# A change to a kernel

A Trainium2 kernel in raw Bass. Each change is traced through the code before it is run; then its result is given, and at the end why.

## The inputs

The reference program's inputs, by name, type and shape:

~~~text
L0_attn_x: float32 [1, 4096, 256]
L0_attn_w_in_local: float32 [768, 256]
L0_attn_b_in_local: float32 [768]
L0_attn_w_out_local: float32 [256, 256]
L0_attn_b_out_local: float32 [256]
L0_attn_w_in_global: float32 [768, 256]
L0_attn_b_in_global: float32 [768]
L0_attn_w_out_global: float32 [256, 256]
L0_attn_b_out_global: float32 [256]
L0_ffn_gate_weight: float32 [32, 256]
L0_ffn_e_score_correction_bias: float32 [32]
L0_ffn_experts_gate_up: float32 [32, 256, 256]
L0_ffn_experts_down: float32 [32, 256, 128]
L0_ffn_shared_gate_w: float32 [256, 256]
L0_ffn_shared_up_w: float32 [256, 256]
L0_ffn_shared_down_w: float32 [256, 256]
~~~

## The kernel

This version passes the check below. Parts that the changes do not touch are left out, as marked.

~~~python
from contextlib import ExitStack
import numpy as np
import concourse.bass as bass
from concourse import mybir
F32 = mybir.dt.float32
I32 = mybir.dt.int32
U32 = mybir.dt.uint32
ALU = mybir.AluOpType
ACT = mybir.ActivationFunctionType
X_AXIS = mybir.AxisListType.X
P = 128
D = 256
KC = D // P
T = 4096
NT = T // P
E = 32
I = 128
# ... lines 18 to 21 left out
TOPG = 4
SCALE = 2.5
HALF = 0.5
SEG = 64
NSEG = T // SEG
HL, HDL = 8, 32
HG, HDG = 4, 64
# ... lines 29 to 36 stand in the diff
def positive(eng, sem, value):
    if isinstance(value, int) and value <= 0:
        return
    eng.wait_ge(sem, value)
def by_pairs(eng, n, body):
    body(0, 0)
    body(1, 1)
    with eng.Fori(1, n // 2) as pair:
        body(pair * 2, 0)
        body(pair * 2 + 1, 1)
def visits(i, r, n, per):
    return per * (i // n) if isinstance(i, int) else i * (per // n) - (per // n) * r
def exists(i):
    return not isinstance(i, int) or 0 <= i < NT
def pair_exists(p):
    return not isinstance(p, int) or 0 <= p < NT // 2
def pairs_by_two(eng, body, last):
    body(0, 0)
    body(1, 1)
    with eng.Fori(1, NT // 4 - 1) as g:
        body(g * 2, 0)
        body(g * 2 + 1, 1)
    for p in range(NT // 2 - 2, last):
        body(p, p % 2)
class Steps:
    def __init__(self, eng, sem):
        self.eng, self.sem, self.base, self.n = eng, sem, 0, 0
    def rebase(self, base):
        self.base, self.n = base, 0
    def did(self, ins):
        ins.then_inc(self.sem, 1)
        self.n += 1
    def sync(self):
        self.eng.wait_ge(self.sem, self.base + self.n)
    def then(self, ins):
        self.did(ins)
        self.sync()
    def then_alone(self, ins, passed):
        self.then(ins)
        self.eng.sem_inc(passed, 1)
def build(nc, x_in, gate_t, gate_bias, wgu_in, wdn_in, wsg_in, wsu_in, wsd_in,
          wi_l, bi_l, wo_l, bo_l, wi_g, bi_g, wo_g, bo_g, out):
    ctx = ExitStack()
    with ctx:
        def sb(name, shape, dt=F32):
# ... lines 82 to 88 stand in the diff
        wdn = sb("wdn", [P, E * D])
        wsgu = sb("wsgu", [P, KC, 2 * SI])
        wsd = sb("wsd", [P, SI // P, D])
        wgate = sb("wgate", [P, KC, E])
        wil = sb("wil", [P, KC, 3 * D])
        wol = sb("wol", [P, KC, D])
# ... lines 95 to 100 left out
        ident = sb("ident", [P, P])
        ones = sb("ones", [P, P])
        before = sb("before", [P, P])
        seg_mean = sb("seg_mean", [P, 4, 8])
        iota_e = sb("iota_e", [P, E])
        iota_cap = sb("iota_cap", [P, E])
        iota_thr = sb("iota_thr", [P, E])
        iota_blk = sb("iota_blk", [P, 2])
        tok6 = sb("tok6", [P, NT])
        magic = sb("magic", [P, 1])
        padt = sb("padt", [P, ROW])
# ... lines 112 to 135 left out
        cw = sb("cw", [P, 2, E])
        csum = sb("csum", [P, 3, 2])
        slot = sb("slot", [P, 2, E])
        base = sb("base", [P, E])
        idx = sb("idx", [P, 4, 8], I32)
        tbl = sb("tbl", [P, 6, E])
# ... lines 142 to 148 stand in the diff
        sg = sb("sg", [P, 2, I])
        hb = sb("hb", [P, 2, I])
        hbt = sb("hbt", [P, 2, I])
        yb = sb("yb", [P, 4, D])
        picked = sb("picked", [P, 2, E])
        wcol = sb("wcol", [P, 4])
        dcol = sb("dcol", [P, 4])
        didx = sb("didx", [P, 4], I32)
        ans = sb("ans", [P, 2, TOPK * D])
        HALF_ANS = TOPK // 2 * D
        red = [[sb("red", [P, D])[:], hb[:].rearrange("p j i -> p (j i)")],
               [sg[:].rearrange("p j i -> p (j i)"), xbt[:, 0, :]]]
        xn = yb
        xs = yb
        ssg = sb("ssg", [P, 2, SI])
        hsh = sb("hsh", [P, 2, SI])
# ... lines 165 to 170 stand in the diff
            v = flat[:, at[0]:at[0] + n]
            at[0] += n
            if len(shape) == 2:
                v = v.rearrange("p (a b) -> p a b", a=shape[0])
            return v
        xn2 = share(D)
# ... lines 177 to 182 left out
        means = flat[:, TOPK * D * 2 - 2 * 4 * D:]
# ... lines 184 to 188 left out
        rden = sb("rden", [P, HL])
        selt = sb("selt", [NSEG, P])
        glob = sb("glob", [NSEG, D])
        bvb = hsh[:].rearrange("p j s -> p (j s)")[:, 0:2 * KC * NSEG].rearrange("p (k s) -> p k s", k=2 * KC)
        ps = ctx.enter_context(nc.psum_tensor("ps", [P, 8, 512], F32))
        ld_x = [sem(f"ld_x{k}") for k in range(3)]
# ... lines 195 to 200 stand in the diff
        ppassed = sem("pool_passed")
        pstep = sem("pool_step")
        block = ctx.enter_context(nc.Block())
        class RouteSems:
            def __init__(self, n):
                s = lambda name: sem(f"{name}_{n}")
                self.xn = s("rt_xn")
                self.xt = s("rt_xt")
                self.xts = s("rt_xts")
                self.store = [s("rt_store0"), s("rt_store1")]
                self.lg = s("rt_lg")
                self.ex = s("rt_ex")
# ... lines 213 to 219 stand in the diff
                self.scat = [s(f"rt_scat{q}") for q in range(4)]
        class ExpertSems:
            def __init__(self, n):
                self.n = n
                s = lambda name: sem(f"{name}_{n}")
# ... lines 225 to 231 stand in the diff
                self.pick = s("ex_pick")
                self.gu = s("ex_gu")
                self.sg = s("ex_sg")
                self.h = s("ex_h")
                self.ht = s("ex_ht")
                self.hts = s("ex_hts")
# ... lines 238 to 241 left out
        class CombineSems:
            def __init__(self, n):
                s = lambda name: sem(f"{name}_{n}")
                self.ans = [[s(f"cb_ans{half}_{j}") for j in range(2)] for half in range(2)]
# ... lines 246 to 254 left out
        R = [RouteSems(n) for n in range(2)]
        X = [ExpertSems(n) for n in range(2)]
# ... lines 257 to 274 left out
        a_ex = sem("at_ex")
        a_pr = sem("at_prob")
        a_pt = sem("at_pt")
        a_pts = sem("at_pts")
        a_o = sem("at_o")
        a_ots = sem("at_ots")
# ... lines 281 to 287 stand in the diff
            for k in range(3):
                sp.dma_start(xres[:, X_PIECES[k]:X_PIECES[k + 1], :],
                             x_tiles[:, X_PIECES[k]:X_PIECES[k + 1], :]).then_inc(ld_x[k], 16)
                if k == 0:
                    sp.dma_start(wgate[:], gate_t.rearrange("(c p) e -> p c e", p=P)).then_inc(ld_gate, 16)
                    sp.dma_start(gbias[:], gate_bias.rearrange("(a e) -> a e", a=1).to_broadcast([P, E])
                                 ).then_inc(ld_gate, 16)
        def load_dense(sp):
            sp.dma_start(wsgu[:, :, 0:SI], wsg_in.rearrange("(c p) s -> p c s", p=P)).then_inc(ld_small, 16)
            sp.dma_start(wsgu[:, :, SI:2 * SI], wsu_in.rearrange("(c p) s -> p c s", p=P)).then_inc(ld_small, 16)
            sp.dma_start(wsd[:], wsd_in.rearrange("(c p) d -> p c d", p=P)).then_inc(ld_small, 16)
            for dst, src in ((wil, wi_l), (wol, wo_l), (wig, wi_g), (wog, wo_g)):
                sp.dma_start(dst[:], src.rearrange("(c p) d -> p c d", p=P)).then_inc(ld_small, 16)
            with nc.allow_non_contiguous_dma(reason="biases to partitions, once"):
                sp.dma_start(bil[:], bi_l.rearrange("(c p) -> p c", p=P)).then_inc(ld_small, 16)
                sp.dma_start(big[:], bi_g.rearrange("(c p) -> p c", p=P)).then_inc(ld_small, 16)
# ... lines 304 to 313 stand in the diff
                part = bass.ds(p * (4 * I), 4 * I)
                sp.dma_start(wgu[:, c, part], wgu_in[c][:, part]).then_inc(ld_exp, 16)
        def sp_route(sp, s, more=None):
            def store(i, j):
                sp.wait_ge(s.xts, i + 1)
                sp.dma_start(xnt_dram[bass.ds(i, 1)].rearrange("a p d -> (a p) d"),
                             xnt[:, j, :]).then_inc(s.store[j], 16)
            def pair(p):
                for j in range(2):
                    store(p * 2 + j, j)
                if more:
                    more(p)
# ... lines 326 to 347 stand in the diff
                    sp.dma_start(blk[:, q, :], rows_dram[bass.ds(first, P), :]).then_inc(s.ld[q], 16)
            body(0, True)
            with sp.Fori(1, NB // 4) as g:
                body(g, False)
        def sp_combine(sp, x, s, r, last):
            for q in range(4):
# ... lines 354 to 357 left out
            def load_tokens(i, q):
                sp.dma_start(xs[:, q, :], xnt_dram[bass.ds(i, 1)].rearrange("a p d -> (a p) d")
                             ).then_inc(s.xs[q], 16)
            def load_answers(i, j):
                for half in range(2):
                    positive(sp, s.red[half], i - 1)
                    part = slice(half * HALF_ANS, (half + 1) * HALF_ANS)
                    sp.dma_start(ans[:, j, part], ans_v[bass.ds(i, 1)][:, :, part].rearrange("a p d -> (a p) d")
                                 ).then_inc(s.ans[half][j], 16)
# ... lines 367 to 370 left out
            with sp.Fori(0, NT // 4 - 1) as g:
# ... lines 372 to 378 left out
        def make_consts(pool):
            st = Steps(pool, pstep)
            st.did(pool.memset(ones[:], 1.0))
            st.did(pool.memset(sel[:, 2, :], 0.0))
            st.did(pool.memset(padt[:, 0:COL_DEST], 0.0))
            st.did(pool.memset(padt[:, COL_DEST:ROW], float(NOWHERE)))
            st.did(pool.memset(prob[:], 0.0))
            st.did(pool.memset(seg_mean[:], 0.0))
            st.sync()
            pool.affine_select(out=ident[:], in_=ones[:], compare_op=ALU.is_equal, fill=0.0, base=0,
                               pattern=[[-1, P]], channel_multiplier=1).then_inc(consts, 1)
            pool.affine_select(out=before[:], in_=ones[:], compare_op=ALU.is_gt, fill=0.0, base=0,
                               pattern=[[1, P]], channel_multiplier=-1).then_inc(consts, 1)
            for q in range(4):
                for g in range(2):
                    st.then(pool.memset(seg_mean[g * SEG:(g + 1) * SEG, q, 2 * q + g:2 * q + g + 1], 1.0 / SEG))
            pool.sem_inc(consts, 1)
            def iota(dst, pattern, first, mul):
# ... lines 397 to 403 stand in the diff
            iota(magic[:], [[0, 1]], MAGIC, 0)
        N_CONST = 9
        def pool_route(pool, s):
            def body(g, q0):
                p = g * 2 + q0 // 2
                pool.wait_ge(s.slots, p + 1)
                pool.wait_ge(s.rx, p + 1)
                pool.sem_inc(s.take, 1)
                for q in (q0, q0 + 1):
                    for k in range(TOPK):
                        pool.indirect_dma_start(
                            out=rows_dram, out_offset=bass.IndirectOffsetOnAxis(ap=idx[:, q, k:k + 1], axis=0),
                            in_=rows[:, q, :], in_offset=None).then_inc(s.scat[q], 16)
            with pool.Fori(0, NT // 4) as g:
                body(g, 0)
                body(g, 2)
        def pool_experts(pool, s):
            with pool.Fori(0, NB // 4) as g:
                for q in range(4):
                    pool.wait_ge(s.y, g * 4 + (q + 1))
                    pool.sem_inc(s.take, 1)
                    pool.indirect_dma_start(
                        out=answers_dram, out_offset=bass.IndirectOffsetOnAxis(ap=didx[:, q:q + 1], axis=0),
                        in_=yb[:, q, :], in_offset=None, bounds_check=T * TOPK - 1,
                        oob_is_err=False).then_inc(s.scat[q], 16)
        def pool_combine(pool, s):
            def body(i, j):
                for half in range(2):
                    pool.wait_ge(s.red[half], i + 1)
                    if half == 1:
                        pool.wait_ge(s.part, i * 2 + 1)
                    pool.sem_inc(ppassed, 1)
                    pool.tensor_tensor(xtile(i), xtile(i), red[half][j], ALU.add).then_inc(s.part, 1)
# ... lines 437 to 442 left out
        def mm(out_, lhs, rhs, start=True, stop=True):
            return nc.tensor.matmul(out_, lhs, rhs, start=start, stop=stop)
        def pe_route_t(pe, s, i, q):
            pe.wait_ge(s.xn, i + 1)
            positive(pe, s.xts, i)
            for c in range(KC):
                m = pe.transpose(ps[:, RT, c * P:(c + 1) * P], xn[:, q, c * P:(c + 1) * P], ident[:])
            m.then_inc(s.xt, 1)
        def pe_route_lg(pe, s, i, q):
            pe.wait_ge(s.xts, i + 1)
            j = q % 2
            for c in range(KC):
                m = mm(ps[:, RT, LG0 + j * E:LG0 + (j + 1) * E], xnt[:, j, c * P:(c + 1) * P], wgate[:, c, :],
# ... lines 456 to 458 left out
        def pe_route_rk(pe, s, p, bank):
            pe.wait_ge(s.sel, p + 1)
            rk = lambda k, n: ps[:, bank, RK0 + k * E:RK0 + (k + n) * E]
            mm(rk(0, 3), before[:], sel[:], stop=False)
            mm(rk(1, 2), ones[:], sel[:, 0:1, :].to_broadcast([P, 2, E]), start=False, stop=False)
            mm(rk(2, 1), ones[:], sel[:, 1, :], start=False).then_inc(s.rk, 1)
        def pe_route(pe, s):
# ... lines 466 to 472 left out
            def body(p, k):
                transposed(p + 1, 1 - k)
                positive(pe, s.rkr, p)
                pe_route_rk(pe, s, p, VO)
            transposed(0, 0)
            pairs_by_two(pe, body, NT // 2)
        def pe_table(pe, s):
# ... lines 480 to 485 stand in the diff
            now = [pe.alloc_register(f"expert_now{j}_{s.n}") for j in range(2)]
            old = [pe.alloc_register(f"expert_old{j}_{s.n}") for j in range(2)]
            pe.wait_ge(s.tab, 1)
            pe.wait_ge(ld_exp, 16 * 3 * (NT // 2))
            pe.reg_load(now[0], itab[0:1, 0:1])
            pe.reg_mov(now[1], 0)
            pe.reg_mov(old[0], 0)
            pe.reg_mov(old[1], 0)
            def tx(n, q):
                pe.wait_ge(s.ld[q], 16 * (n // 4 + 1) if isinstance(n, int) else n * 4 + (16 - 4 * q))
                for c in range(KC):
                    m = pe.transpose(ps[:, TX + q % 2, c * P:(c + 1) * P], blk[:, q, c * P:(c + 1) * P], ident[:])
                m.then_inc(s.tx, 1)
            def step(n, q, first=False, m=None):
                j = q % 2
                if m is None or n < NB:
                    e = pe.snap(now[j], min_val=0, max_val=E - 1)
                    pe.wait_ge(s.xt, n + 1)
                    for c in range(KC):
                        g = mm(ps[:, GU + j, 0:2 * I], xbt[:, j, c * P:(c + 1) * P],
                               wgu[:, c, bass.ds(e * (2 * I), 2 * I)], start=(c == 0), stop=(c == KC - 1))
                    g.then_inc(s.gu, 1)
                if m is None or n + 1 < NB:
                    pe.reg_mov(old[1 - j], now[1 - j])
                    pe.reg_load(now[1 - j], itab[0:1, bass.ds(n + 1, 1)])
                elif n + 1 == NB:
                    pe.reg_mov(old[1 - j], now[1 - j])
                if m is None or n >= 2:
                    e2 = pe.snap(old[j], min_val=0, max_val=E - 1)
                    if m is not None and n >= NB:
                        e2 = pe.snap(old[j] if n == NB else old[j], min_val=0, max_val=E - 1)
                    pe.wait_ge(s.hts, n - 1)
                    positive(pe, s.y, n - 3)
                    mm(ps[:, DN + j, 0:D], hbt[:, j, :], wdn[:, bass.ds(e2 * D, D)]).then_inc(s.d, 1)
                if m is None or 1 <= n < NB + 1:
                    pe.wait_ge(s.h, n)
                    pe.transpose(ps[:, HT + 1 - j, 0:P], hb[:, 1 - j, :], ident[:]).then_inc(s.ht, 1)
# ... lines 523 to 527 left out
        def pe_experts_run(pe, s):
# ... lines 529 to 531 left out
            with pe.Fori(1, NB // 4 - 1) as g:
# ... lines 533 to 536 left out
        def pe_combine(pe, s):
            def gate_up(i, q):
                pe.wait_ge(s.xs[q], 16 * (i // 4 + 1) if isinstance(i, int) else i * 4 + (16 - 4 * q))
                for k in range(4):
                    for c in range(KC):
                        m = mm(ps[:, q % 2, k * P:(k + 1) * P], wsgu[:, c, k * P:(k + 1) * P],
                               xs[:, q, c * P:(c + 1) * P], start=(c == 0), stop=(c == KC - 1))
                m.then_inc(s.gu, 1)
            def down(i, q):
# ... lines 546 to 548 left out
                for c in range(SI // P):
                    m = mm(ps[:, 2 + q, 0:D], hsh[:, j, c * P:(c + 1) * P], wsd[:, c, :],
# ... lines 551 to 556 left out
            with pe.Fori(1, NT // 4) as g:
# ... lines 558 to 561 left out
        def pe_means(pe):
            out_ = ps[:].rearrange("p b n -> p (b n)")
            with pe.Fori(0, NT // 4) as g:
                for q in range(4):
                    pe.wait_ge(m_xn, g * 4 + (q + 1))
                    pe.sem_inc(m_passed, 1)
                    mm(out_[0:8, bass.ds(g * D, D)], seg_mean[:, q, :], rows[:, q, 0:D],
                       start=(q == 0), stop=(q == 3)).then_inc(m_mm, 1)
            pe.wait_ge(m_sb, 2)
            for c in range(KC):
                for g in range(NT // 4):
                    m = pe.transpose(ps[:, 4, c * NSEG + 8 * g:c * NSEG + 8 * (g + 1)],
                                     means[0:8, g * D + c * P:g * D + (c + 1) * P], ident[0:8, 0:8])
            m.then_inc(m_t, 1)
        def pe_global(pe):
            pe.wait_ge(g_v, 1)
            xg = lambda c: xn2t[:, c * NSEG:(c + 1) * NSEG]
            for m_ in range(4):
                for c in range(KC):
                    m = mm(ps[:, 1, m_ * NSEG:(m_ + 1) * NSEG], wig[:, c, m_ * P:(m_ + 1) * P], xg(c),
                           start=(c == 0), stop=(c == KC - 1))
            m.then_inc(g_p, 1)
            for c in range(KC):
                m = mm(ps[0:NSEG, 2, 0:D], xg(c), wig[:, c, 2 * D:3 * D], start=(c == 0), stop=(c == KC - 1))
            m.then_inc(g_p, 1)
            pe.wait_ge(g_v, 2)
            for h in range(HG):
                r, c = HDG * (h % 2), h // 2
                m = mm(ps[0:NSEG, 3 + h % 2, c * NSEG:(c + 1) * NSEG], qkt[r:r + HDG, c, 0:NSEG],
# ... lines 591 to 593 left out
            for h in range(HG):
                m = pe.transpose(ps[0:NSEG, 5, h * NSEG:(h + 1) * NSEG], ssub[0:NSEG, h, :],
                                 ident[0:NSEG, 0:NSEG])
            m.then_inc(g_p, 1)
            pe.wait_ge(g_v, 4)
            for h in range(HG):
                m = mm(ps[0:NSEG, 6, h * HDG:(h + 1) * HDG], pt[0:NSEG, h, 0:NSEG],
# ... lines 601 to 603 left out
            for c in range(KC):
                m = pe.transpose(ps[:, 7, c * NSEG:(c + 1) * NSEG], red[0][0][0:NSEG, c * P:(c + 1) * P],
                                 ident[0:NSEG, 0:NSEG])
            m.then_inc(g_p, 1)
            pe.wait_ge(g_v, 6)
            for c in range(KC):
                mm(ps[0:NSEG, 0, 0:D], ot[:, c * NSEG:(c + 1) * NSEG], wog[:, c, :], start=(c == 0), stop=False)
                mm(ps[0:NSEG, 0, 0:D], bvb[:, c, :], wol[:, c, :], start=False, stop=False)
                m = mm(ps[0:NSEG, 0, 0:D], bvb[:, KC + c, :], wog[:, c, :], start=False, stop=(c == KC - 1))
            m.then_inc(g_p, 1)
        def pe_qk(pe, i):
            pe.wait_ge(a_xts, i + 1)
            positive(pe, a_pts, i - 1)
            for q in range(4):
                for c in range(KC):
                    m = mm(ps[:, QK, q * P:(q + 1) * P], wil[:, c, q * P:(q + 1) * P],
                           xn2t[:, c * P:(c + 1) * P], start=(c == 0), stop=(c == KC - 1))
            m.then_inc(a_qk, 1)
        def pe_v(pe, i):
            positive(pe, a_vs, i)
            for c in range(KC):
                m = mm(ps[:, VO, 0:D], xn2t[:, c * P:(c + 1) * P], wil[:, c, 2 * D:3 * D],
                       start=(c == 0), stop=(c == KC - 1))
            m.then_inc(a_v, 1)
        def pe_t2(pe, i):
# ... lines 629 to 631 left out
            for c in range(KC):
                m = pe.transpose(ps[:, T2, AFTER_S + c * P:AFTER_S + (c + 1) * P],
                                 xn2[:, c * P:(c + 1) * P], ident[:])
            m.then_inc(a_xt, 1)
        def pe_out(pe, i):
            pe.wait_ge(a_ots, i + 1)
            for c in range(KC):
                mm(ps[:, OUT, D:2 * D], ot[:, c * P:(c + 1) * P], wol[:, c, :],
                   start=(c == 0), stop=False)
            pe.wait_ge(a_sel, i + 1)
            mm(ps[:, OUT, D:2 * D], selt[:], glob[:], start=False, stop=True).then_inc(a_out, 1)
        def pe_mix(pe, i, j):
            pe.wait_ge(a_pts, i + 1)
            pe.wait_ge(a_vs, i + 1)
            for c in range(KC):
                for r in range(4):
                    h = 4 * c + r
                    m = mm(ps[HDL * r:HDL * (r + 1), HD, c * P:(c + 1) * P],
                           vv[:, j, h * HDL:(h + 1) * HDL], pt[:, h, :])
            m.then_inc(a_o, 1)
        def pe_attend(pe, i, j, between):
# ... lines 653 to 658 left out
            for c in range(2):
                for g in range(2):
                    for r in range(4):
                        a, b = HDL * r, SEG * g
                        m = mm(ps[b:b + SEG, r, c * SEG:(c + 1) * SEG], qkt[a:a + HDL, c, b:b + SEG],
# ... lines 664 to 683 left out
            for h in range(HL):
                m = pe.transpose(ps[:, QK + h // 4, (h % 4) * P:(h % 4 + 1) * P], prob[:, h, :], ident[:])
            m.then_inc(a_pt, 1)
            turn("last")
        def pe_pass_b(pe, s):
            def body(p, k):
                def first():
# ... lines 691 to 693 left out
                def ranks():
                    if pair_exists(p - 2):
                        pe.wait_ge(a_ex, min(p * 2 + 2, NT) if isinstance(p, int) else p * 2 + 2)
# ... lines 697 to 706 left out
                if pair_exists(p - 1):
                    odd["after v"] = first
                    odd["last"] = lambda: pe_route_lg(pe, s, p * 2 - 1, 2 * (1 - k) + 1)
                if pair_exists(p - 3):
                    pe.wait_ge(s.rkr, p - 2)
# ... lines 712 to 714 left out
                else:
# ... lines 716 to 719 left out
                    if pair_exists(p - 1):
                        first()
                        second()
                        odd["last"]()
# ... lines 724 to 754 left out
        def act_experts(act, s):
# ... lines 756 to 776 left out
            with act.Fori(2, NB // 2 - 1) as pair:
# ... lines 778 to 787 left out
        def act_global(act):
# ... lines 789 to 793 left out
            act.activation(ssub[0:NSEG, 0:HG, :], ssub[0:NSEG, HG:2 * HG, :], ACT.Exp,
                           scale=float(HDG) ** -0.5).then_inc(g_a, 1)
# ... lines 796 to 806 left out
        def act_heads(act, i):
# ... lines 808 to 810 left out
            act.copy(selt[:].rearrange("s (g t) -> s g t", g=2),
                     ident[0:NSEG, bass.ds(i * 2, 2)].unsqueeze(2).to_broadcast([NSEG, 2, SEG])
# ... lines 813 to 821 left out
        def act_attend(act, i, j, between):
# ... lines 823 to 827 left out
            turn("first")
# ... lines 829 to 831 left out
            for h in range(HL):
                r, c = h % 4, h // 4
                a = act.activation(ssub[:, h, :], ps[:, r, c * SEG:(c + 1) * SEG], ACT.Exp,
                                   bias=nmax[:, h:h + 1], scale=float(HDL) ** -0.5,
                                   accum_out=psum_[:, h:h + 1])
# ... lines 837 to 843 left out
            turn("last")
        def act_pass_b(act, s):
            def body(p, k):
                even, odd = {}, {}
                if pair_exists(p - 2):
                    even["first"] = lambda: act_route_ex(act, s, p - 2)
                if pair_exists(p - 1):
                    odd["after v"] = lambda: act_route_xt(act, s, p * 2 - 2, 2 * (1 - k))
                def last():
# ... lines 853 to 856 left out
                odd["last"] = last
# ... lines 858 to 873 left out
        def inverse_root(st, var, y, a, b, steps=3):
            v = nc.vector
            st.then(v.tensor_scalar(a, var, EPS, None, ALU.add))
            st.then(v.tensor_scalar(b.bitcast(I32), a.bitcast(I32), 1, None, ALU.arith_shift_right))
            st.then(v.tensor_scalar(y.bitcast(I32), b.bitcast(I32), -1.0, float(MAGIC), ALU.mult, ALU.add))
            newton(st, y, a, b, steps)
        def newton(st, y, a, b, steps):
            v = nc.vector
            for _ in range(steps):
                st.then(v.tensor_tensor(b, y, y, ALU.mult))
                st.then(v.scalar_tensor_tensor(out=b, in0=b, scalar=-0.5, in1=a, op0=ALU.mult, op1=ALU.mult))
                st.then(v.scalar_tensor_tensor(out=y, in0=b, scalar=1.5, in1=y, op0=ALU.add, op1=ALU.mult))
        def tile_stats(v, st, i):
            st.then_alone(v.bn_stats(stats[:], xres[:, bass.ds(i, 1), :].rearrange("p a d -> p (a d)")), vpassed)
            st.then(v.bn_aggr(mv1[:], stats[:]))
        def xtile(i):
            return xres[:, bass.ds(i, 1), :].rearrange("p a d -> p (a d)")
        def mean_of(i):
            return mv[:, bass.ds(i, 1), 0:1].rearrange("p a b -> p (a b)")
        def v_statistics(v, st, i, n, steps=3):
            st.sync()
            v.sem_inc(vpassed, 1)
            for t in range(n):
                st.did(v.bn_stats(stats4[:, t, :], xtile(i + t)))
            st.sync()
            v.sem_inc(vpassed, 1)
            for t in range(n):
                st.did(v.bn_aggr(mv4[:, t, :], stats4[:, t, :]))
# ... lines 902 to 904 left out
        def v_norm(v, s, p, k, at):
            positive(v, s.xt, p * 2 - 2)
            positive(v, s.rx, p - 1)
            for t in range(2):
                v.tensor_scalar(xn[:, 2 * k + t, :], xtile(p * 2 + t), mv4[:, at + t, 0:1],
                                rstd4[:, at + t:at + t + 1], ALU.subtract, ALU.mult).then_inc(s.xn, 1)
        def v_route_groups(v, st, s, p):
            def both(f):
                st.sync()
                v.sem_inc(vpassed, 1)
                for t in range(2):
                    st.did(f(t))
            v.wait_ge(s.ex, p + 1)
            st.then(v.tensor_scalar(ex[:], ex[:], 1.0, None, ALU.add))
            st.then(v.reciprocal(sc[:], ex[:]))
            st.then(v.tensor_tensor(sfc[:], sc[:], gbias[:].unsqueeze(1).to_broadcast([P, 2, E]), ALU.add))
            st.did(v.tensor_reduce(gmax[:], sfc[:].rearrange("p t (g e) -> p t g e", g=NG), X_AXIS, ALU.max))
# ... lines 922 to 924 left out
            st.then(v.tensor_tensor(
                og[:], gi8[:, :, 0:TOPG].unsqueeze(3).to_broadcast([P, 2, TOPG, NG]),
                iota_e[:, 0:NG].unsqueeze(1).unsqueeze(1).to_broadcast([P, 2, TOPG, NG]), ALU.is_equal))
            st.then(v.tensor_reduce(gkeep[:], og[:].rearrange("p t k g -> p t g k"), X_AXIS, ALU.add))
            st.did(v.tensor_tensor(msk[:].rearrange("p t (g e) -> p t g e", g=NG),
                                   sfc[:].rearrange("p t (g e) -> p t g e", g=NG),
                                   gkeep[:].unsqueeze(3).to_broadcast([P, 2, NG, GS]), ALU.mult))
        def v_route_six(v, st, s, p):
            def both(f):
                st.sync()
                v.sem_inc(vpassed, 1)
                for t in range(2):
                    st.did(f(t))
            both(lambda t: v.max(out=t8[:, t, :], in_=msk[:, t, :]))
            both(lambda t: v.max_index(out=ti8[:, t, :], in_max=t8[:, t, :], in_values=msk[:, t, :]))
            st.sync()
            st.then(v.tensor_tensor(
                oh[:], ti8[:, :, 0:TOPK].unsqueeze(3).to_broadcast([P, 2, TOPK, E]),
                iota_e[:].unsqueeze(1).unsqueeze(1).to_broadcast([P, 2, TOPK, E]), ALU.is_equal))
# ... lines 944 to 956 stand in the diff
            st.did(v.tensor_tensor(cw[:], sc[:], sel[:, 0:2, :], ALU.mult))
            for t in range(2):
                st.did(v.tensor_tensor_scan(nth[:, t, :], ones[:, 0:E], sel[:, t, :], 0.0, ALU.mult, ALU.add))
            st.sync()
            for q in (2 * k, 2 * k + 1):
                positive(v, s.scat[q], visits(p, k, 2, 16 * TOPK))
            st.did(v.tensor_reduce(csum[:, 0, :], cw[:], X_AXIS, ALU.add))
            for t in range(2):
                st.did(v.tensor_scalar(rows[:, 2 * k + t, COL_DEST:ROW], nth[:, t, :],
                                       tok6[:, bass.ds(p * 2 + t, 1)], None, ALU.add))
            st.sync()
            st.then(v.tensor_scalar(csum[:, 1, :], csum[:, 0, :], 1e-20, None, ALU.add))
            st.then(v.reciprocal(csum[:, 2, :], csum[:, 1, :]))
            st.did(v.scalar_tensor_tensor(out=rows[:, two, COL_W:COL_W + E], in0=cw[:], scalar=SCALE * HALF,
                                          in1=csum[:, 2, :].unsqueeze(2).to_broadcast([P, 2, E]),
                                          op0=ALU.mult, op1=ALU.mult))
        def v_route_slots(v, st, s, p, k):
            v.wait_ge(s.rkr, p + 1)
            st.then(v.tensor_tensor(ohs[:], oh[:], slot[:].unsqueeze(2).to_broadcast([P, 2, TOPK, E]), ALU.mult))
            with nc.allow_low_precision(reason="one whole number and zeros"):
                v.tensor_reduce(idx[:, 2 * k:2 * k + 2, 0:TOPK], ohs[:], X_AXIS, ALU.add).then_inc(s.slots, 1)
        def v_pairs(v, st, body, last, steps):
            body(0, 0)
            body(1, 1)
            start = st.base + st.n
            with v.Fori(1, NT // 4 - 1) as g:
# ... lines 983 to 987 left out
            for p in range(NT // 2 - 2, last):
                body(p, p % 2)
        ROUTE_STEPS = 27
        def v_route(v, st, s):
            st.then(v.tensor_copy(base[:], iota_cap[:]))
# ... lines 993 to 995 left out
            def body(p, k):
# ... lines 997 to 1003 left out
                if isinstance(p, int) and p < 2:
# ... lines 1005 to 1012 left out
        def v_table(v, st, r, s):
            cnt, nb, cum = tbl[:, 0, :], tbl[:, 1, :], tbl[:, 2, :]
            st.then(v.tensor_tensor(cnt, base[:], iota_cap[:], ALU.subtract))
            st.then(v.tensor_tensor(cmp_[:], cnt.unsqueeze(2).to_broadcast([P, E, E]),
                                    iota_thr[:].unsqueeze(1).to_broadcast([P, E, E]), ALU.is_gt))
            st.then(v.tensor_reduce(nb, cmp_[:], X_AXIS, ALU.add))
            st.then(v.tensor_tensor_scan(cum, ones[:, 0:E], nb, 0.0, ALU.mult, ALU.add))
# ... lines 1020 to 1025 stand in the diff
                st.then(v.tensor_reduce(scol, start, X_AXIS, ALU.max))
                st.then(v.tensor_tensor(fcol, iota_blk[:, h:h + 1], scol, ALU.subtract))
# ... lines 1028 to 1040 stand in the diff
            start = st.base + st.n
            st.rebase(start)
            def pick(n, q):
                v.wait_ge(s.ld[q], 16 * (n // 4 + 1) if isinstance(n, int) else n * 4 + (16 - 4 * q))
                positive(v, s.pick, n * 2)
                positive(v, s.h, n - 3)
                for k, (col, out_) in enumerate(((COL_W, wcol), (COL_DEST, dcol))):
                    v.scalar_tensor_tensor(
                        out=picked[:, k, :], in0=iota_e[:], scalar=etab[:, bass.ds(n, 1)],
                        in1=blk[:, q, col:col + E], op0=ALU.is_equal, op1=ALU.mult,
                        accum_out=out_[:, q:q + 1]).then_inc(s.pick, 1)
            def step(n, q, m=None):
                j = q % 2
                if m is None or n < NB:
                    v.wait_ge(s.sg, n + 1)
                    positive(v, s.ht, n - 1)
                    v.wait_ge(s.pick, n * 2 + 2)
                    v.scalar_tensor_tensor(out=hb[:, j, :], in0=ps[:, GU + j, I:2 * I],
                                           scalar=wcol[:, q:q + 1], in1=sg[:, j, :],
                                           op0=ALU.mult, op1=ALU.mult).then_inc(s.h, 1)
                if m is None or n >= 2:
# ... lines 1062 to 1068 stand in the diff
                if m is None or n + 2 < NB:
                    pick(n + 2, (q + 2) % 4)
            pick(0, 0)
            pick(1, 1)
            for n in range(4):
                step(n, n % 4, m=0)
            one = 1
            with v.Fori(1, NB // 4 - 1) as g:
# ... lines 1077 to 1082 left out
        def v_combine(v, st, s, last):
            def hidden(i, j):
                v.wait_ge(s.sg, i + 1)
                positive(v, s.d, i - 1)
                v.tensor_tensor(hsh[:, j, :], ssg[:, j, :], ps[:, j, SI:2 * SI], ALU.mult).then_inc(s.h, 1)
            def stats_of(i):
# ... lines 1089 to 1091 left out
                st.did(v.bn_stats(stats[:], xtile(i)))
            def finish_stats(i, q):
                st.did(v.bn_aggr(mv4[:, q, :], stats[:]))
                if q == 3:
                    st.sync()
                    st.did(v.tensor_copy(mv[:, bass.ds(i - 3, 4), :], mv4[:]))
            def final(i, q):
                v.wait_ge(s.part, i * 2 + 2)
                v.wait_ge(s.d, i + 1)
                v.scalar_tensor_tensor(out=xtile(i), in0=ps[:, 2 + q, 0:D], scalar=HALF, in1=xtile(i),
                                       op0=ALU.mult, op1=ALU.add).then_inc(s.sum, 1)
            def body(i, q):
# ... lines 1104 to 1106 left out
                stats_now = not last and exists(i - 2)
                if stats_now:
                    stats_of(i - 2)
                for half in range(2):
                    v.wait_ge(s.ans[half][j], 16 + visits(i, j, 2, 16))
                    positive(v, s.part, i * 2 - 3 + half)
                    part = ans[:, j, half * HALF_ANS:(half + 1) * HALF_ANS]
                    v.tensor_reduce(red[half][j], part.rearrange("p (k d) -> p d k", k=TOPK // 2),
                                    X_AXIS, ALU.add).then_inc(s.red[half], 1)
# ... lines 1116 to 1124 left out
            start = st.base + st.n
            four = 0 if last else 2 * 4 + 1
            with v.Fori(1, NT // 4 - 1) as g:
# ... lines 1128 to 1135 left out
            if not last:
# ... lines 1137 to 1141 left out
        def v_means(v, st):
            st.sync()
            inverse_root(st, mv[:, :, 1], rstd[:], newt[:, 0, :], newt[:, 1, :])
            def body(i, q):
                positive(v, m_mm, i - 3)
                v.tensor_scalar(rows[:, q, 0:D], xtile(i), mean_of(i), rstd[:, bass.ds(i, 1)],
                                ALU.subtract, ALU.mult).then_inc(m_xn, 1)
            for q in range(4):
                body(q, q)
            with v.Fori(1, NT // 4) as g:
                for q in range(4):
                    body(g * 4 + q, q)
        def v_global(v, st):
            v.wait_ge(m_mm, NT)
            v.tensor_copy(means[0:8, 0:4 * D].rearrange("p (b n) -> p b n", b=2), ps[0:8, 0:2, :]).then_inc(m_sb, 1)
            for k, b in enumerate((bil, big)):
                for c in range(KC):
                    st.did(v.tensor_copy(bvb[:, k * KC + c, :],
# ... lines 1160 to 1164 left out
            v.tensor_tensor(qkt[:, :, 0:NSEG], ps[:, 1, 0:4 * NSEG].rearrange("p (m t) -> p m t", m=4),
                            big[:, 0:4].unsqueeze(2).to_broadcast([P, 4, NSEG]), ALU.add).then_inc(g_v, 1)
# ... lines 1167 to 1170 left out
            v.tensor_tensor(ssub[0:NSEG, HG:2 * HG, :].rearrange("p (c r) k -> p r c k", c=2), sview,
                            mview.unsqueeze(3).to_broadcast([NSEG, 2, 2, NSEG]), ALU.subtract).then_inc(g_v, 1)
            v.wait_ge(g_a, 2)
            st.then(v.tensor_reduce(smax[0:NSEG, 0:HG], ssub[0:NSEG, 0:HG, :], X_AXIS, ALU.add))
# ... lines 1175 to 1179 left out
            v.tensor_tensor(red[0][0][0:NSEG, :].rearrange("p (h d) -> p h d", h=HG),
                            ps[0:NSEG, 6, 0:D].rearrange("p (h d) -> p h d", h=HG),
                            rden[0:NSEG, 0:HG].unsqueeze(2).to_broadcast([NSEG, HG, HDG]),
                            ALU.mult).then_inc(g_v, 1)
# ... lines 1184 to 1186 left out
            st.then(v.tensor_tensor(glob[:], ps[0:NSEG, 0, 0:D], bout[0:NSEG, 0, :], ALU.add))
            v.tensor_tensor(glob[:], glob[:], bout[0:NSEG, 1, :], ALU.add).then_inc(g_v, 1)
        def v_xn2(v, i):
            positive(v, a_xt, i)
            v.tensor_scalar(xn2, xtile(i), mean_of(i), rstd[:, bass.ds(i, 1)],
                            ALU.subtract, ALU.mult).then_inc(a_xn, 1)
        def v_out(v, i):
            v.wait_ge(a_out, i + 1)
            v.tensor_tensor(xtile(i), ps[:, OUT, D:2 * D], xtile(i), ALU.add).then_inc(a_x2, 1)
        def v_attend(v, st, i, between):
# ... lines 1197 to 1203 left out
            v.tensor_scalar(nmax[:], smax[:], -float(HDL) ** -0.5, None, ALU.mult).then_inc(a_max, 1)
# ... lines 1205 to 1210 left out
            for g in range(2):
                rows_ = slice(g * SEG, (g + 1) * SEG)
                m = v.tensor_tensor(prob[rows_, :, rows_], ssub[rows_, :, :],
                                    rden[rows_, :].unsqueeze(2).to_broadcast([SEG, HL, SEG]), ALU.mult)
# ... lines 1215 to 1218 left out
            turn("last")
        def v_pass_b(v, st, s):
            def body(p, k):
# ... lines 1222 to 1229 left out
                if pair_exists(p - 1):
                    even["last"] = statistics
                if pair_exists(p - 2):
# ... lines 1233 to 1237 left out
                    odd["last"] = slots
# ... lines 1239 to 1257 left out
            st.then(v.tensor_copy(base[:], iota_cap[:]))
# ... lines 1259 to 1262 left out
        out_tiles = out.rearrange("b (n p) d -> p (b n) d", p=P)
        @block.sync
        def _(sp):
            load_inputs(sp)
            def more(p):
                if isinstance(p, int):
# ... lines 1269 to 1279 stand in the diff
        def _(pool):
            make_consts(pool)
            pool_route(pool, R[0])
            pool_experts(pool, X[0])
            pool_combine(pool, C[0])
            pool_route(pool, R[1])
            pool_experts(pool, X[1])
            pool_combine(pool, C[1])
        @block.tensor
        def _(pe):
            pe.wait_ge(consts, N_CONST)
            pe.wait_ge(ld_gate, 32)
            pe_route(pe, R[0])
            pe.wait_ge(ld_small, N_SMALL)
            pe_table(pe, X[0])
            pe_experts_run(pe, X[0])
# ... lines 1296 to 1298 left out
            pe.wait_ge(g_v, 7)
            pe_pass_b(pe, R[1])
            pe_table(pe, X[1])
            pe_experts_run(pe, X[1])
            pe_combine(pe, C[1])
        @block.scalar
# ... lines 1305 to 1318 stand in the diff
                n = NT // 4
                act.wait_ge(C[1].sum, (k + 1) * n)
                act.dma_start(out_tiles[:, k * n:(k + 1) * n, :],
                              xres[:, k * n:(k + 1) * n, :]).then_inc(C[1].out, 16)
            act.wait_ge(C[1].out, 64)
        @block.vector
        def _(v):
            st = Steps(v, vstep)
            v.wait_ge(consts, N_CONST)
            v_route(v, st, R[0])
            v_table(v, st, R[0], X[0])
            v_experts(v, st, X[0])
            v_combine(v, st, C[0], False)
            v_means(v, st)
            v.wait_ge(ld_small, N_SMALL)
            v_global(v, st)
            v_pass_b(v, st, R[1])
            v_table(v, st, R[1], X[1])
            v_experts(v, st, X[1])
            v_combine(v, st, C[1], True)
def kernel(L0_attn_x, L0_attn_w_in_local, L0_attn_b_in_local, L0_attn_w_out_local, L0_attn_b_out_local,
# ... lines 1340 to 1345 left out
    arrays = {
        "in_x": c(L0_attn_x),
        "in_gate": c(np.asarray(L0_ffn_gate_weight).T),
# ... lines 1349 to 1351 left out
        "in_shared_gate": c(np.asarray(L0_ffn_shared_gate_w).T),
        "in_shared_up": c(np.asarray(L0_ffn_shared_up_w).T),
        "in_shared_down": c(np.asarray(L0_ffn_shared_down_w).T),
        "in_wi_local": c(np.asarray(L0_attn_w_in_local).T),
        "in_bi_local": c(L0_attn_b_in_local),
        "in_wo_local": c(np.asarray(L0_attn_w_out_local).T),
        "in_bo_local": c(L0_attn_b_out_local),
        "in_wi_global": c(np.asarray(L0_attn_w_in_global).T),
        "in_bi_global": c(L0_attn_b_in_global),
        "in_wo_global": c(np.asarray(L0_attn_w_out_global).T),
# ... lines 1362 to 1364 left out
    args = [nc.dram_tensor(n, a.shape, F32, kind="ExternalInput").ap() for n, a in arrays.items()]
    args.append(nc.dram_tensor("out", L0_attn_x.shape, F32, kind="ExternalOutput").ap())
# ... lines 1367 to 1369 left out
~~~

## The check

Each version is built for the chip and then run in the instruction-level simulator with its race detector on. The run must end, and the outputs must be finite and agree with the reference within bounds. A version can fail by a data race, a semaphore race, a deadlock, NaN or inf, wrong values, a read of memory that it has not written, or a refusal by the build. The simulator fills memory that was never written with NaN and refuses most reads of bytes that still belong to an earlier tile.

## Change 1, to the kernel above

~~~diff
--- before.py
+++ after.py
@@ -29,8 +29,7 @@
 EPS = 1e-5
 ROW = D + 2 * E
 COL_W, COL_DEST = D, D + E
-CAP = T + P
-DUMMY = E * CAP
+CAP = P + T
 NOWHERE = 2 * T * TOPK
 NB = 224
 MAGIC = 0x5F3759DF
@@ -82,7 +81,7 @@
             return ctx.enter_context(nc.sbuf_tensor(name, shape, dt))
         def sem(name):
             return ctx.enter_context(nc.semaphore(name))
-        rows_dram = nc.dram_tensor("dispatch_rows", [DUMMY + P, ROW], F32).ap()
+        rows_dram = nc.dram_tensor("dispatch_rows", [E * CAP, ROW], F32).ap()
         answers_dram = nc.dram_tensor("answers", [T * TOPK, D], F32).ap()
         xnt_dram = nc.dram_tensor("normed_transposed", [NT, P, D], F32).ap()
         wgu = sb("wgu", [P, KC, E * 2 * I])
@@ -142,7 +141,6 @@
         tcol = sb("tcol", [P, 12])
         etab = sb("etab", [P, 2 * P])
         itab = sb("itab", [1, 4 * P], I32)
-        ptab = sb("ptab", [1, E], I32)
         blk = sb("blk", [P, 4, ROW])
         rows = blk
         xbt = sb("xbt", [P, 2, D])
@@ -165,6 +163,8 @@
         diag = ssg[:].rearrange("p j (a b) -> p (j a) b", a=2)
         flat = ans[:].rearrange("p j n -> p (j n)")
         cmp_ = flat[:, 0:E * E].rearrange("p (e j) -> p e j", e=E)
+        diag_twice = flat[:, E * E:E * E + 2 * P].rearrange("p (h b) -> p h b", h=2)
+        skip = flat[:, E * E + 2 * P:E * E + 4 * P]
         at = [0]
         def share(*shape):
             n = int(np.prod(shape))
@@ -195,6 +195,7 @@
         ld_gate = sem("ld_gate")
         ld_small = sem("ld_small")
         ld_exp = sem("ld_exp")
+        padded = sem("padded")
         consts = sem("consts")
         vstep = sem("vector_step")
         vpassed = sem("vector_passed")
@@ -213,7 +214,6 @@
                 self.sel = s("rt_sel")
                 self.rk = s("rt_rk")
                 self.rkr = s("rt_rkr")
-                self.ends = s("rt_ends")
                 self.rx = s("rt_rx")
                 self.slots = s("rt_slots")
                 self.take = s("rt_take")
@@ -225,7 +225,6 @@
                 self.cnt = s("tb_diag")
                 self.bc = s("tb_bc")
                 self.tab = s("tb_tab")
-                self.pad = [s("tb_pad_sp"), s("tb_pad_act")]
                 self.ld = [s(f"ex_ld{q}") for q in range(4)]
                 self.tx = s("ex_tx")
                 self.xt = s("ex_xt")
@@ -281,7 +280,7 @@
         a_sel = sem("at_sel")
         a_out = sem("at_out")
         a_x2 = sem("at_x2")
-        N_SMALL = 16 * 12
+        N_SMALL = 16 * 11
         X_PIECES = (0, 4, 8, NT)
         def load_inputs(sp):
             x_tiles = x_in.rearrange("b (n p) d -> p (b n) d", p=P)
@@ -304,10 +303,12 @@
             for k, b in enumerate((bo_l, bo_g)):
                 sp.dma_start(bout[:, k, :], b.rearrange("(a d) -> a d", a=1).to_broadcast([P, D])
                              ).then_inc(ld_small, 16)
-            sp.wait_ge(consts, N_CONST)
-            sp.dma_start(rows_dram[DUMMY:DUMMY + P, :], padt[:]).then_inc(ld_small, 16)
         def load_experts(sp, p):
             assert E == NT
+            if isinstance(p, int):
+                sp.wait_ge(consts, N_CONST)
+            for k in range(2):
+                sp.dma_start(rows_dram[bass.ds(p * (2 * CAP) + k * CAP, P), :], padt[:]).then_inc(padded, 16)
             sp.dma_start(wdn[:, bass.ds(p * (2 * D), 2 * D)], wdn_in[:, bass.ds(p * (2 * D), 2 * D)]
                          ).then_inc(ld_exp, 16)
             for c in range(KC):
@@ -326,22 +327,16 @@
             pair(0)
             with sp.Fori(1, NT // 2) as p:
                 pair(p)
-        def pad_experts(eng, r, s, half):
-            eng.wait_ge(r.ends, 1)
-            with eng.Fori(0, E // 2) as k:
-                first = eng.value_load(ptab[0:1, bass.ds(k * 2 + half, 1)], min_val=0, max_val=DUMMY - P)
-                eng.dma_start(rows_dram[bass.ds(first, P), :], padt[:]).then_inc(s.pad[half], 16)
         def sp_experts(sp, r, s):
             sp.wait_ge(s.tab, 1)
             for q in range(4):
                 sp.wait_ge(r.scat[q], 16 * TOPK * (NT // 4))
-            for j in range(2):
-                sp.wait_ge(s.pad[j], 16 * (E // 2))
+            sp.wait_ge(padded, 16 * E)
             sp.wait_ge(ld_small, N_SMALL)
             def body(g, peeled):
                 for q in range(4):
                     n = g * 4 + q
-                    first = sp.value_load(itab[0:1, bass.ds(n + 2 * P, 1)], min_val=0, max_val=DUMMY)
+                    first = sp.value_load(itab[0:1, bass.ds(n + 2 * P, 1)], min_val=0, max_val=E * CAP - P)
                     if not peeled:
                         sp.wait_ge(s.tx, n - 3)
                         sp.wait_ge(s.pick, n * 2 - 6)
@@ -397,7 +392,7 @@
                 pool.iota(dst, pattern=pattern, base=first, channel_multiplier=mul,
                           allow_small_or_imprecise_dtypes=True).then_inc(consts, 1)
             iota(iota_e[:], [[1, E]], 0, 0)
-            iota(iota_cap[:], [[CAP, E]], 0, 0)
+            iota(iota_cap[:], [[CAP, E]], P, 0)
             iota(iota_thr[:], [[P, E]], 0, 0)
             iota(iota_blk[:], [[P, 2]], 0, 1)
             iota(tok6[:], [[TOPK * P, NT]], -1, TOPK)
@@ -480,6 +475,8 @@
             pe.wait_ge(s.cnt, 1)
             for k in range(4):
                 m = mm(ps[:, 0, k * P:(k + 1) * P], ones[:], diag[:, k, :])
+            for h in range(2):
+                m = mm(ps[:, 1, h * P:(h + 1) * P], ones[:], diag_twice[:, h, :])
             m.then_inc(s.bc, 1)
         TX, GU, HT, DN = 0, 2, 4, 6
         def pe_experts(pe, s):
@@ -944,13 +941,9 @@
             v.tensor_reduce(sel[:, 0:2, :], oh[:].rearrange("p t k e -> p t e k"), X_AXIS, ALU.add).then_inc(s.sel, 1)
         def v_route_ranks(v, st, s, p, bank):
             v.wait_ge(s.rk, p + 1)
-            last = isinstance(p, int) and p == NT // 2 - 1
             st.then(v.tensor_tensor(slot[:], ps[:, bank, RK0:RK0 + 2 * E].rearrange("p (t e) -> p t e", t=2),
                                     base[:].unsqueeze(1).to_broadcast([P, 2, E]), ALU.add))
             v.tensor_tensor(base[:], ps[:, bank, RK0 + 2 * E:RK0 + 3 * E], base[:], ALU.add).then_inc(s.rkr, 1)
-            if last:
-                v.wait_ge(s.rkr, p + 1)
-                v.tensor_copy(ptab[:], base[0:1, :]).then_inc(s.ends, 1)
         def v_route_weights(v, st, s, p, k):
             two = slice(2 * k, 2 * k + 2)
             v.wait_ge(s.sel, p + 1)
@@ -1020,6 +1013,7 @@
             for h in range(2):
                 ge, start = tbl[:, 3, :], tbl[:, 4, :]
                 ecol, scol, fcol = (tcol[:, 3 * h + k:3 * h + k + 1] for k in range(3))
+                lcol = tcol[:, 8 + h:9 + h]
                 st.then(v.tensor_scalar(ge, cum, iota_blk[:, h:h + 1], None, ALU.is_le))
                 st.did(v.tensor_reduce(ecol, ge, X_AXIS, ALU.add))
                 st.then(v.tensor_tensor(start, ge, cum, ALU.mult))
@@ -1028,13 +1022,22 @@
                 st.then(v.tensor_scalar(fcol, fcol, float(P), None, ALU.mult))
                 st.then(v.tensor_scalar(tcol[:, 6 + h:7 + h], ecol, float(CAP), None, ALU.mult))
                 st.then(v.tensor_tensor(fcol, fcol, tcol[:, 6 + h:7 + h], ALU.add))
-                st.then(v.tensor_scalar(fcol, fcol, float(DUMMY), None, ALU.min))
+                st.then(v.scalar_tensor_tensor(out=start, in0=iota_e[:], scalar=ecol, in1=base[:],
+                                               op0=ALU.is_equal, op1=ALU.mult, accum_out=lcol))
+                st.then(v.tensor_scalar(lcol, lcol, -2.0 * P, None, ALU.add))
+                st.did(v.tensor_tensor(tcol[:, 10 + h:11 + h], fcol, lcol, ALU.subtract))
+                st.then(v.tensor_tensor(fcol, fcol, lcol, ALU.min))
+                st.then(v.tensor_scalar(fcol, fcol, float(P), None, ALU.add))
+                st.then(v.tensor_scalar(fcol, fcol, 0.0, None, ALU.max))
                 st.then(v.tensor_scalar(ecol, ecol, float(E - 1), None, ALU.min))
                 st.did(v.tensor_scalar(diag[:, h, :], ident[:], ecol, None, ALU.mult))
-                st.then(v.tensor_scalar(diag[:, 2 + h, :], ident[:], fcol, None, ALU.mult))
+                st.did(v.tensor_scalar(diag[:, 2 + h, :], ident[:], fcol, None, ALU.mult))
+                st.then(v.tensor_scalar(diag_twice[:, h, :], ident[:], tcol[:, 10 + h:11 + h], None, ALU.mult))
             v.sem_inc(s.cnt, 1)
             v.wait_ge(s.bc, 1)
             st.did(v.tensor_copy(etab[:], ps[:, 0, 0:2 * P]))
+            st.did(v.tensor_scalar(skip, ps[:, 1, 0:2 * P], iota_blk[:, 0:1], float(NOWHERE),
+                                   ALU.is_gt, ALU.mult))
             st.then(v.tensor_copy(itab[:], ps[0:1, 0, :]))
             v.sem_inc(s.tab, 1)
         def v_experts(v, st, s):
@@ -1062,7 +1065,7 @@
                     k = (q + 2) % 4
                     positive(v, s.scat[k],
                              16 * ((n - 2) // 4) if isinstance(n, int) else n * 4 - (8 + 4 * k))
-                    st.did(v.tensor_copy(didx[:, k:k + 1], dcol[:, k:k + 1]))
+                    st.did(v.tensor_tensor(didx[:, k:k + 1], dcol[:, k:k + 1], skip[:, bass.ds(n - 2, 1)], ALU.add))
                     v.wait_ge(s.d, n - 1)
                     v.tensor_copy(yb[:, k, :], ps[:, DN + j, 0:D]).then_inc(s.y, 1)
                     st.sync()
@@ -1269,11 +1272,9 @@
                     load_dense(sp)
                 load_experts(sp, p)
             sp_route(sp, R[0], more)
-            pad_experts(sp, R[0], X[0], 0)
             sp_experts(sp, R[0], X[0])
             sp_combine(sp, X[0], C[0], R[0], False)
             sp_route(sp, R[1])
-            pad_experts(sp, R[1], X[1], 0)
             sp_experts(sp, R[1], X[1])
             sp_combine(sp, X[1], C[1], R[1], True)
         @block.gpsimd
@@ -1305,14 +1306,12 @@
         def _(act):
             act.wait_ge(consts, N_CONST)
             act_route(act, R[0])
-            pad_experts(act, R[0], X[0], 1)
             act_experts(act, X[0])
             act_combine(act, C[0])
             act.wait_ge(ld_small, N_SMALL)
             act_global(act)
             act.wait_ge(g_v, 7)
             act_pass_b(act, R[1])
-            pad_experts(act, R[1], X[1], 1)
             act_experts(act, X[1])
             act_combine(act, C[1])
             for k in range(4):
~~~

### Trace

1. The hunks in order.
 - `DUMMY` goes; `CAP` is still 4224; `rows_dram` has `E * CAP` = 135168 rows.
 - `ptab`, `ends`, `pad` and `pad_experts` go.
 - `diag_twice` and `skip` become views of `ans`; semaphore `padded` is added.
 - `N_SMALL` falls from 192 to 176.
 - `load_experts` issues two pad DMAs per call.
 - `sp_experts` waits on `padded`, and its register bound changes.
 - `iota_cap` starts at P.
 - `pe_table` writes PSUM bank 1.
 - The last-pair copy and its `rkr` wait leave `v_route_ranks`.
 - `v_table` gains `lcol`, `tcol` 8 to 11 and the `skip` computation.
 - `didx` becomes an add.
 - The `pad_experts` calls leave SP and ACT.

2. Layout. Expert e owns rows e*4224 to e*4224+4223. The pad fills the first 128 and data starts at e*4224+128. The worst case of 4096 tokens ends exactly at the next expert. `slot` adds ranks to `base`, copied from the shifted `iota_cap`, so no scatter reaches a pad row. `cnt = base - iota_cap` still yields the count.

3. Pad DMAs. `more(0)` has an int p, so `wait_ge(consts, N_CONST)` comes before the first read of `padt`, and the later register trips follow it on SP. Each p writes experts 2p and 2p+1. Sixteen calls give 32 DMAs and 512 increments, and `padded` is waited only at 16*32 = 512. Intermediate values of this shared DMA semaphore, with its DMAs unordered, say nothing, but the full total does. In round 1 the wait is already met and the pads are intact.

4. `N_SMALL`: three shared weights, four attention weights, two input biases and two `bout` rows make 11 DMAs, or 176. The lost `consts` wait reappears in `load_experts`.

5. Block starts. Take cnt = 300, so three blocks. Before the new lines fcol is e*CAP + 0, 128 or 256. The one-hot sum gives lcol = e*CAP+428, then minus 256 is e*CAP+172. The overlaps are -172, -44 and 84. The starts become e*CAP+128, +256 and +300. The last reads rows 300 to 427, ending at the last token. Its first 84 rows belong to block 1 too, and partitions 0 to 83 get `skip` = 49152. With cnt = 5, lcol is e*CAP-123, the overlap is 123 and the start is e*CAP+5: 123 pad rows, then five data rows. All are written.

6. Unused blocks. ecol is 32, the one-hot finds nothing and lcol is -256. The overlap exceeds 135000, so every partition is skipped. fcol becomes -256, then -128, then 0. Rows 0 to 127 are expert 0's pad. The clamp of ecol to 31 comes afterwards. Pad destination plus skip is 98304, outside the bound 24575, and the scatter drops it. The greatest start stays within `E * CAP - P`. These integers are exact in fp32.

7. Could stale rows from round 0 be read in round 1? Every block ends at or before the current `base[e]`, and rows below that are pad or freshly scattered. The `scat` waits cover the scattering. No stale row is used.

8. Is `base` complete when the table reads it after the removed wait? `v_route_slots` waits `s.rkr` to p+1 on the same engine, and pair 15 also needs its slots before the table. The call for the last pair is in left-out lines; scattering all tokens needs it.

9. `tcol` is [P, 12]. Columns 3h+k use 0 to 5, then 6, 7, 8, 9, 10 and 11. None collides. `start` is overwritten by the one-hot product only after its reduction passed through `st.then`. `lcol` is written by the accumulator output and waited for.

10. Neighbours without a wait: `st.did(v.tensor_tensor(tcol[:, 10 + h:11 + h], fcol, lcol, ALU.subtract))` and then `st.then(v.tensor_tensor(fcol, fcol, lcol, ALU.min))`. The second overwrites `fcol`, which the first reads. Is this write after read a race? Neither reads the other's result. The Trainium skill's VectorE page says the next op normally starts after the pipeline empties, warns that this does not protect a read after a write, and notes that an instruction that is not held may start earlier. Both here read inputs and write outputs from partition 0, so no quadrant change holds the second. The queue is strict FIFO, and the older op takes its single element per partition first. Existing code is more cautious: `positive(v, s.h, n - 3)` guards `wcol`, and `st.sync()` separates the `didx` read of `dcol` from the next pick. This pair remains the doubtful one: physically benign, dependent on the detector's treatment of a same-engine overwrite.

11. PSUM bank 1. PE writes it after `s.cnt`, which follows the route or attention results VectorE consumed. VectorE reads it for `skip`, and `st.then` on `itab` waits for all three reads before `s.tab`. `pe_experts` waits `s.tab` before reusing the bank as TX+1. The reads are on VectorE alone, so no other engine collides there. Four transfers fill bank 0 and two fill 256 columns of bank 1, each starting its own group on disjoint columns.

12. `ans` aliases. `cmp_` ends at 1024, `diag_twice` covers 1024 to 1279 and `skip` 1280 to 1535 of 3072. `diag_twice` is synchronised before `s.cnt`. In round 1 the area overlaps attention scratch; `v_out` needs PE's last output, which follows the earlier matmuls in order. `skip` must survive the experts. `red` uses `hb`, `sg`, `xbt` and its own buffer, none in `ans`. `load_answers` overwrites it only in combine, where answers require every expert scatter; the scatter waits `s.y`, increment of an op after the `didx` add. The exact waits at combine's start are left out.

13. The `didx` add. At step n, k is (n-2)%4 and the column is n-2, matching `dcol`. The last, n = 225, uses column 223 of 256. Both inputs are [P, 1] in SBUF starting at partition 0. The `skip` instruction mixes a pointer scalar and an immediate, with one PSUM input. These forms are legal.

14. Removed ACT and SP loops: their semaphores have no printed remaining waiter. SP still waits `s.tab` and `scat`; ACT's own expert waits are left out, but its removed padding produced no data for it.

15. Weighing: arithmetic, written rows, counts and aliases close. The riskiest new access is the overwrite of `fcol` in step 10, closed only by VectorE's in-order reads; a detector report there is the main way to fail. The long-lived new data in `ans`, `skip`, is closed by `s.y` before the scatters. The forecast is a pass.

Verdict before the run: it passes the check (chance of passing: 68 in 100).

### Result

The version passed the check.

## Why change 1 passed

A near version failed with a data race:

~~~text
RaceCondition: Single-core race (core 0)
WRITE(answers) without proper synchronization with prior op WRITE(answers) that updates ex_scat0_0 to 48, but this WRITE only waited on ex_scat0_0 >= 32. Both are SDMA packets (numbered per (queue, engine) ring, over the whole run, in the order their producers registered them): prior is packet #200 on SWDGE queue 0 (qPoolDynamic) engine 7; current is packet #201 on SWDGE queue 0 (qPoolDynamic) engine 0: different SDMA engines of one queue, and nothing but a waited semaphore orders packets across engines. Remedy: wait the earlier DMA's semaphore before issuing the later one, or keep every packe [cut]
[cut]
~~~

From that version to this one:

~~~diff
--- before.py
+++ after.py
@@ -164,4 +164,6 @@
         flat = ans[:].rearrange("p j n -> p (j n)")
         cmp_ = flat[:, 0:E * E].rearrange("p (e j) -> p e j", e=E)
+        diag_twice = flat[:, E * E:E * E + 2 * P].rearrange("p (h b) -> p h b", h=2)
+        skip = flat[:, E * E + 2 * P:E * E + 4 * P]
         at = [0]
         def share(*shape):
@@ -474,4 +476,6 @@
             for k in range(4):
                 m = mm(ps[:, 0, k * P:(k + 1) * P], ones[:], diag[:, k, :])
+            for h in range(2):
+                m = mm(ps[:, 1, h * P:(h + 1) * P], ones[:], diag_twice[:, h, :])
             m.then_inc(s.bc, 1)
         TX, GU, HT, DN = 0, 2, 4, 6
@@ -1022,4 +1026,5 @@
                                                op0=ALU.is_equal, op1=ALU.mult, accum_out=lcol))
                 st.then(v.tensor_scalar(lcol, lcol, -2.0 * P, None, ALU.add))
+                st.did(v.tensor_tensor(tcol[:, 10 + h:11 + h], fcol, lcol, ALU.subtract))
                 st.then(v.tensor_tensor(fcol, fcol, lcol, ALU.min))
                 st.then(v.tensor_scalar(fcol, fcol, float(P), None, ALU.add))
@@ -1027,8 +1032,11 @@
                 st.then(v.tensor_scalar(ecol, ecol, float(E - 1), None, ALU.min))
                 st.did(v.tensor_scalar(diag[:, h, :], ident[:], ecol, None, ALU.mult))
-                st.then(v.tensor_scalar(diag[:, 2 + h, :], ident[:], fcol, None, ALU.mult))
+                st.did(v.tensor_scalar(diag[:, 2 + h, :], ident[:], fcol, None, ALU.mult))
+                st.then(v.tensor_scalar(diag_twice[:, h, :], ident[:], tcol[:, 10 + h:11 + h], None, ALU.mult))
             v.sem_inc(s.cnt, 1)
             v.wait_ge(s.bc, 1)
             st.did(v.tensor_copy(etab[:], ps[:, 0, 0:2 * P]))
+            st.did(v.tensor_scalar(skip, ps[:, 1, 0:2 * P], iota_blk[:, 0:1], float(NOWHERE),
+                                   ALU.is_gt, ALU.mult))
             st.then(v.tensor_copy(itab[:], ps[0:1, 0, :]))
             v.sem_inc(s.tab, 1)
@@ -1058,5 +1066,5 @@
                     positive(v, s.scat[k],
                              16 * ((n - 2) // 4) if isinstance(n, int) else n * 4 - (8 + 4 * k))
-                    st.did(v.tensor_copy(didx[:, k:k + 1], dcol[:, k:k + 1]))
+                    st.did(v.tensor_tensor(didx[:, k:k + 1], dcol[:, k:k + 1], skip[:, bass.ds(n - 2, 1)], ALU.add))
                     v.wait_ge(s.d, n - 1)
                     v.tensor_copy(yb[:, k, :], ps[:, DN + j, 0:D]).then_inc(s.y, 1)
~~~

Blocks are 128 rows wide, and the change slides the last block of an expert back so that it ends at the last token. Neighbouring blocks can therefore read the same rows of `rows_dram`. With 300 tokens the starts are 128, 256 and 300 past `e * CAP`, so the third block repeats 84 rows of the second, each with the same destination in `answers`.

`tcol[:, 10 + h:11 + h]` holds that overlap, and `diag_twice` spreads it over the partitions. The line `ALU.is_gt, ALU.mult` then gives `skip` the value `NOWHERE` on partitions below the overlap. `skip[:, bass.ds(n - 2, 1)], ALU.add` pushes those entries of `didx` past `bounds_check=T * TOPK - 1`. Each answer row thus has one writer.

The near version has only `tensor_copy(didx[:, k:k + 1], dcol[:, k:k + 1])`. Its message reports two unordered writes of `answers`. The earlier one raises `ex_scat0_0` to 48, while the later one waited only for 32. Slot 0 gets 16 per scatter, so the earlier is its third scatter, block 8. The later is likely a nearby block of the same expert, as the message printed does not name it.

The deciding rule is in the message and in the Trainium skill's DMA page: only a waited semaphore orders packets across engines.

The trace in hindsight. The forecast was right. Step 5 decided it: its 84 shared rows and the `skip` on partitions 0 to 83 recount correctly, as do 123 pad rows for a count of 5. Step 6 adds the bounds check that drops the redirected rows. The trace never says that the shared rows would otherwise be two unordered writes of `answers`, and step 15 ranked the `fcol` overwrite as riskiest instead. The result settles the doubt of step 10 for the checker only; the pair's behaviour on a chip is not run. Steps 8, 12 and 14 lean on left-out lines: the last pair's call, the waits at combine's start, and ACT's own waits. Steps 5, 6 and 12 use a `TOPK` of 6 whose definition is not printed.

To carry over. When a change slides fixed-size blocks so that they overlap, check that each repeated row's scatter is masked, sent out of bounds or issued after the earlier scatter is known complete, as by a wait on its semaphore, because sharing a queue does not order the writes of two scatters.
